# A change to a kernel

A Trainium2 kernel in Tile. Each change is traced through the code before it is run; then its result is given, and at the end why.

## The inputs

From the reference program:

~~~python
kernel_name = 'mk_seq_postln_d2_jaxref_r4_9bc4da'
~~~

The reference program's inputs, by name, type and shape:

~~~text
L0_attn_data: float32 [4, 1024, 1024]
L0_attn_weight: float32 [1024, 1024]
L0_attn_mask: int32 [1024, 1024]
L0_ffn_weight: float32 [1024, 1024]
L0_ffn_bias: float32 [1024]
L0_ffn_lora_A: float32 [3, 16, 1024]
L0_ffn_lora_B: float32 [3, 1024, 16]
L0_ffn_lora_start_indices: int32 [4]
L1_attn_Win: float32 [128, 1024]
L1_attn_bin: float32 [128]
L1_attn_ln1_w: float32 [4, 128]
L1_attn_ln1_b: float32 [4, 128]
L1_attn_phz_re: float32 [4, 128]
L1_attn_phz_im: float32 [4, 128]
L1_attn_lc_re: float32 [4, 128]
L1_attn_lc_im: float32 [4, 128]
L1_attn_sc_lin: float32 [4, 128]
L1_attn_ln2_w: float32 [4, 128]
L1_attn_ln2_b: float32 [4, 128]
L1_attn_W1: float32 [4, 512, 128]
L1_attn_b1: float32 [4, 512]
L1_attn_W2: float32 [4, 128, 512]
L1_attn_b2: float32 [4, 128]
L1_attn_lnl_w: float32 [128]
L1_attn_lnl_b: float32 [128]
L1_attn_Wout: float32 [1024, 128]
L1_attn_bout: float32 [1024]
L1_ffn_W: float32 [1024, 1024]
L1_ffn_b: float32 [1024]
L1_ffn_A: float32 [8, 16, 1024]
L1_ffn_B: float32 [8, 1024, 16]
L1_ffn_router_W: float32 [8, 1024]
L1_ffn_router_b: float32 [8]
~~~

## The kernel

This version passes the check below.

~~~python
from contextlib import ExitStack
from functools import partial
import concourse.bass as bass
import concourse.tile as tile
from concourse import mybir
from concourse._compat import with_exitstack
from concourse.bass import ds
from concourse.masks import make_identity
F32 = mybir.dt.float32
I32 = mybir.dt.int32
AF = mybir.ActivationFunctionType
ALU = mybir.AluOpType
AX = mybir.AxisListType
PSUM = bass.MemoryType.PSUM
P = 128
NB = 4
S = 1024
D = 1024
NT = NB * S // P
TB = S // P
KC = D // P
HF = 512
BLK = 32
N_LORA, R0 = 3, 16
N_EXP, R1 = 8, 16
LORA_SCALE0 = 1.0
LORA_SCALE1 = 2.0
Q_START, Q_STOP = 179, S - 1
DEPTH, DIM, DFF = 4, 128, 512
FC = DFF // P
EPS = 1e-5
U = 512
NU = NB * S // U
HU = U // 2
LAYER = 13
_NAMES = ["ln1_w", "ln1_b", "phz_re", "phz_im", "lc_re", "lc_im", "sc_lin", "ln2_w", "ln2_b", "b2"]
COL = {n: i * DEPTH for i, n in enumerate(_NAMES)}
COL["b1"] = len(_NAMES) * DEPTH
COL["bin"] = COL["b1"] + DEPTH * FC
COL["lnl_w"] = COL["bin"] + 1
COL["lnl_b"] = COL["bin"] + 2
NCOL = COL["bin"] + 3
@with_exitstack
def block_kernel(
    ctx: ExitStack,
    tc: tile.TileContext,
    x_d: bass.AP,
    xT_d: bass.AP,
    w0_d: bass.AP,
    mask_d: bass.AP,
    w1_d: bass.AP,
    bias1_d: bass.AP,
    a1_d: bass.AP,
    b1_d: bass.AP,
    start_d: bass.AP,
    win_d: bass.AP,
    par_d: bass.AP,
    mw1_d: bass.AP,
    mw2_d: bass.AP,
    wout_d: bass.AP,
    bout_d: bass.AP,
    w3_d: bass.AP,
    bias3_d: bass.AP,
    a3_d: bass.AP,
    b3_d: bass.AP,
    rw_d: bass.AP,
    rb_d: bass.AP,
    out_d: bass.AP,
):
    nc = tc.nc
    V, A, G, T = nc.vector, nc.scalar, nc.gpsimd, nc.tensor
    NR0 = N_LORA * R0
    NR1 = N_EXP * R1
    const = ctx.enter_context(tc.tile_pool(name="const", bufs=1))
    small = ctx.enter_context(tc.tile_pool(name="small", bufs=2))
    sb = ctx.enter_context(tc.tile_pool(name="sb", bufs=1))
    def dram(name, shape):
        return tc.dram_tile(shape, F32, name=name)
    a1_s = dram("a1_s", [KC, P, D])
    a3_s = dram("a3_s", [KC, P, D])
    a0q_s = dram("a0q_s", [7, 2, P, 4, HU])
    a1q_s = [dram(f"a1q{b}_s", [7, 2, P, 4, HU]) for b in range(NB)]
    a3q_s = [dram(f"a3q{b}_s", [7, P, 4, HF]) for b in range(NB)]
    lo_s = [dram(f"lo{i}_s", [P, D]) for i in range(4)]
    win_s = dram("win_s", [P, KC, DIM])
    wout_s = dram("wout_s", [P, D])
    bias3_s = dram("bias3_s", [1, D])
    mw_s = [dram(f"mw{l}_s", [P, 2 * DFF]) for l in range(DEPTH)]
    ct_s = [dram(f"ct{l}_s", [P, S]) for l in range(DEPTH)]
    sn_s = [dram(f"sn{l}_s", [P, S]) for l in range(DEPTH)]
    x2_s = [[dram(f"x2_{g}_{i}_s", [P, 2, 4, HU]) for i in range(2)] for g in range(NU)]
    x3_s = [dram(f"x3_{g}_s", [P, 2, 2, 2, 4, P]) for g in range(NU)]
    blocks = const.tile([P, P], F32, name="blocks")
    G.memset(blocks, 0.0)
    for i in range(P // BLK):
        G.memset(blocks[ds(i * BLK, BLK), ds(i * BLK, BLK)], 1.0)
    ident = const.tile([P, P], F32, name="ident")
    make_identity(nc, ident)
    ones = const.tile([P, P], F32, name="ones")
    G.memset(ones, 1.0)
    cen = const.tile([P, P], F32, name="cen")
    V.tensor_scalar(cen, ident, -1.0 / DIM, None, ALU.add)
    avg_d = const.tile([P, 32], F32, name="avg_d")
    G.memset(avg_d, 1.0 / D)
    avg_c = const.tile([P, 32], F32, name="avg_c")
    G.memset(avg_c, 1.0 / DIM)
    eps = const.tile([P, 1], F32, name="eps")
    G.memset(eps, EPS)
    par = const.tile([P, NCOL], F32, name="par")
    nc.sync.dma_start(par, par_d)
    def col(name, i=0):
        return par[:, COL[name] + i : COL[name] + i + 1]
    def cols(name, n=DEPTH):
        return par[:, COL[name] : COL[name] + n]
    rad = const.tile([P, DEPTH], F32, name="rad")
    g1i = const.tile([P, DEPTH], F32, name="g1i")
    g2i = const.tile([P, DEPTH], F32, name="g2i")
    b1c = const.tile([P, DEPTH * FC], F32, name="b1c")
    b2c = const.tile([P, DEPTH], F32, name="b2c")
    binc = const.tile([P, 1], F32, name="binc")
    bias1c = const.tile([P, KC], F32, name="bias1c")
    boutc = const.tile([P, KC], F32, name="boutc")
    csc = const.tile([P, DEPTH, P], F32, name="csc")
    sel = const.tile([P, NB], F32, name="sel")
    own = const.tile([P, N_EXP], F32, name="own")
    rw = const.tile([P, KC, N_EXP], F32, name="rw")
    rb = const.tile([P, N_EXP], F32, name="rb")
    def big(name, shape, tag, bufs):
        return sb.tile(shape, F32, name=name, tag=tag, bufs=bufs)
    def half_tile(name):
        return big(name, [P, U], "act", 8)
    def k8(name, shape):
        return big(name, shape, "k8", 8)
    def whole(name, shape):
        return big(name, shape, "whole", 2)
    def pair(name):
        return big(name, [P, 2, D], "pair", 2)
    def block(name, shape):
        return big(name, shape, "blk", 5)
    def c4(name):
        return big(name, [P, D], "c4", 3)
    stp = ctx.enter_context(tc.tile_pool(name="ps_st", bufs=1, space=PSUM))
    mmp = ctx.enter_context(tc.tile_pool(name="ps_mm", bufs=4, space=PSUM))
    pcp = ctx.enter_context(tc.tile_pool(name="ps_pc", bufs=2, space=PSUM))
    stats = stp.tile([P, 2, HU], F32, name="stats")
    def stat(tag, n):
        return stats[:, ("sd", "sc").index(tag), :n]
    accp = ctx.enter_context(tc.tile_pool(name="ps_acc", bufs=1, space=PSUM))
    def bank():
        return mmp.tile([P, U], F32, name="mm", tag="mm")
    def spot(name):
        return pcp.tile([P, U], F32, name=name, tag="pc")
    def centre_rows(w, n, out=None):
        out = w if out is None else out
        rs = small.tile([P, 1], F32, name="crow", tag="crow", bufs=4)
        k = w.shape[0]
        A.activation(w, w, AF.Identity, accum_out=rs[:k])
        V.tensor_scalar(rs[:k], rs[:k], 1.0 / n, None, ALU.mult)
        V.tensor_scalar(out, w, rs[:k], None, ALU.subtract)
    def rstd_rows(sums, n, avg, tag):
        seg = n // 4
        ps = stat(tag, S // 4)
        for j in range(4):
            T.matmul(
                ps[ds(32 * j, 32), :seg], lhsT=avg, rhs=sums[:, ds(j * seg, seg)],
                start=True, stop=True, tile_position=(0, 32 * j),
            )
        sd = small.tile([P, S // 4], F32, name="sd", tag=tag, bufs=1)
        A.activation(sd[:, :seg], ps[:, :seg], AF.Sqrt, bias=eps)
        V.reciprocal(sd[:, :seg], sd[:, :seg])
        return sd, seg
    def spread(dst, sd, seg):
        for j in range(4):
            G.partition_broadcast(
                dst[:, ds(j * seg, seg)], sd[32 * j : 32 * j + 1, :seg], channels=P
            )
    mark = [None]
    def prep_lora(a_d, b_d, ka, kb, n):
        at = c4("at_raw")
        a = at[:, : KC * n].rearrange("p (c n) -> p c n", n=n)
        nc.sync.dma_start(a, a_d)
        aT = c4("aT")
        for g in range(2):
            tp = spot("aTp")
            for c in range(4):
                T.transpose(tp[:n, ds(c * P, P)], a[:, 4 * g + c, :], ident)
            A.copy(aT[:n, ds(g * HF, HF)], tp[:n, :])
        G.dma_start(lo_s[ka][:n, :], aT[:n, :])
        b = c4("b_raw")
        nc.sync.dma_start(b[:n, :], b_d)
        centre_rows(b[:n, :], D)
        G.dma_start(lo_s[kb][:n, :], b[:n, :])
    prep_lora(a1_d, b1_d, 0, 1, NR0)
    starts = small.tile([P, 4], I32, name="starts", bufs=1)
    nc.sync.dma_start(starts, start_d.partition_broadcast(P))
    startf = small.tile([P, 4], F32, name="startf", bufs=1)
    V.tensor_copy(startf, starts)
    need = small.tile([P, 1], F32, name="need", bufs=1)
    G.memset(need, 2.0)
    for row, n in ((R0, 1), (2 * R0, 2), (64, 0), (64 + R0, 1), (64 + 2 * R0, 2)):
        G.affine_select(
            out=need, in_=need, compare_op=ALU.is_ge, fill=2.0 + n,
            base=row - 1, pattern=[[0, 1]], channel_multiplier=-1,
        )
    for b in range(NB):
        le = small.tile([P, 4], F32, name="le")
        V.tensor_scalar(le, startf, float(b), None, ALU.is_le)
        cnt = small.tile([P, 1], F32, name="cnt")
        V.tensor_reduce(cnt, le, AX.X, ALU.add)
        V.tensor_scalar(
            sel[:, b : b + 1], cnt, need, LORA_SCALE0, ALU.is_equal, ALU.mult
        )
    braw = small.tile([2 * KC, P], F32, name="braw", bufs=1)
    nc.sync.dma_start(braw[:KC, :], bias1_d.rearrange("o (c p) -> (o c) p", p=P))
    nc.sync.dma_start(braw[KC:, :], bout_d.rearrange("o (c p) -> (o c) p", p=P))
    btp = stat("sd", 2 * KC)
    T.transpose(btp, braw, ident[: 2 * KC, : 2 * KC])
    bcol = small.tile([P, 2 * KC], F32, name="bcol", bufs=1)
    V.tensor_copy(bcol, btp)
    def centre_cols(dst, src):
        tot = stat("sd", KC)
        T.matmul(tot, lhsT=ones, rhs=src, start=True, stop=True)
        m = small.tile([P, 1], F32, name="mcol")
        V.tensor_reduce(m, tot, AX.X, ALU.add)
        V.tensor_scalar(m, m, 1.0 / D, None, ALU.mult)
        V.tensor_scalar(dst, src, m, None, ALU.subtract)
    centre_cols(bias1c, bcol[:, :KC])
    SLOTS0 = (0, 5, 4, 1, 6, 2, 3)
    SLOTS1 = (0, 5, 4, 1, 3, 2, 6)
    def left_sums(lo, hi, out, e):
        s1, s2, s3, s4 = out
        e.tensor_tensor(s1, lo[1], hi[1], ALU.add)
        e.tensor_tensor(s2, s1, lo[0], ALU.subtract)
        e.tensor_tensor(s3, lo[0], lo[1], ALU.subtract)
        e.tensor_tensor(s4, hi[0], s2, ALU.subtract)
    def right_sums(lo, hi, out, e):
        t1, t2, t3, t4 = out
        e.tensor_tensor(t1, lo[1], lo[0], ALU.subtract)
        e.tensor_tensor(t2, hi[1], t1, ALU.subtract)
        e.tensor_tensor(t3, hi[1], lo[1], ALU.subtract)
        e.tensor_tensor(t4, hi[0], t2, ALU.subtract)
    def halves(w):
        return [w[:, ds(j * HF, HF)] for j in range(2)]
    def store_operands(q, c, w, s1, s2, s4, dma):
        def put_slot(k, t):
            if len(q.shape) == 5:
                dma(q[k, :, :, c, :].rearrange("o p n -> p o n"),
                    t.rearrange("p (o n) -> p o n", n=HU))
            else:
                dma(q[k, :, c, :], t)
        x, y = halves(w[:, 0, :]), halves(w[:, 1, :])
        for k, t in enumerate((x[0], x[1], y[0], y[1], s1, s2, s4)):
            put_slot(k, t)
    def x_tiles():
        return [k8("xT", [P, U // P, 4, P]) for _ in range(2)]
    xT = x_tiles()
    w0 = [None] * KC
    w0p = []
    first = [bank() for _ in range(4)] + [spot("mm") for _ in range(2)]
    def first_x(c):
        return xT[c // 4][:, :, c % 4, :]
    for n, c in enumerate((0, 4, 1, 5, 2, 6, 3, 7)):
        tag, bufs = (("blk", 5), ("h", 2), ("blk", 5), ("blk", 5))[n % 4]
        mk = sb.tile([P, D], I32, name="mk", tag=tag, bufs=bufs)
        nc.sync.dma_start(mk, mask_d[ds(c * P, P), :])
        if c < 4:
            w0p.append(k8("w0", [P, 2, D]))
        w = w0[c] = w0p[c % 4][:, c // 4, :]
        nc.sync.dma_start(w, w0_d[ds(c * P, P), :])
        nc.sync.dma_start(
            first_x(c), xT_d[ds(0, U // P), :, c, :].rearrange("t p n -> p t n")
        )
        rows = small.tile([P, D // BLK], F32, name="rows", tag="rows")
        V.tensor_reduce(rows, mk.rearrange("p (n j) -> p n j", j=BLK), AX.X, ALU.add)
        sums = stat(("sd", "sc")[n % 2], D // BLK)
        T.matmul(sums, lhsT=blocks, rhs=rows, start=True, stop=True)
        keep = small.tile([P, D // BLK, 1], F32, name="keep", tag="keep")
        V.tensor_scalar(keep.rearrange("p n j -> p (n j)"), sums, 0.0, None, ALU.is_gt)
        w3d = w.rearrange("p (n j) -> p n j", j=BLK)
        V.tensor_tensor(w3d, w3d, keep.to_broadcast([P, D // BLK, BLK]), ALU.mult)
        V.tensor_tensor(w[:, ds(c * P, P)], w[:, ds(c * P, P)], ident, ALU.add)
        centre_rows(w, D)
        for o in range(6):
            T.matmul(
                first[o].rearrange("p (t n) -> p t n", n=P), lhsT=w[:, ds(o * P, P)],
                rhs=first_x(c), start=(n == 0), stop=(n == KC - 1),
            )
    last_pe = [None]
    def in_turn(ins):
        if last_pe[0] is not None:
            tc.add_manual_dep(
                ins.ins, last_pe[0].ins.name,
                mybir.DependencyInfo(
                    mybir.DependencyClass.NoSync, mybir.DependencyReason.DATA
                ),
                reason="dense order",
            )
        last_pe[0] = ins
    def product(ps, lhs, rhs, n):
        for c in range(n):
            ins = T.matmul(ps, lhsT=lhs(c), rhs=rhs(c), start=(c == 0), stop=(c == n - 1))
            if c == 0:
                in_turn(ins)
        return ps
    plan = {}
    taken = {}
    clock = [12]
    def put(at, *pieces):
        plan.setdefault(at, []).extend(pieces)
    def put_in(lo, hi, pieces):
        n, most = len(pieces), 0
        while True:
            free = [k for k in range(lo, hi + 1) for _ in range(most + 1 - taken.get(k, 0))]
            if len(free) >= n:
                break
            most += 1
        for i, piece in enumerate(pieces):
            k = free[i * len(free) // n]
            taken[k] = taken.get(k, 0) + 1
            put(k, piece)
    def tick():
        for piece in plan.pop(clock[0], ()):
            piece()
        clock[0] += 1
    def square_in(z, bias, ssum, start):
        s3 = ssum.rearrange("p (t n) -> p t n", n=HU)
        kw = {} if bias is None else dict(bias=bias)
        if start:
            A.activation(s3, z, AF.Square, **kw)
        else:
            sq = big("sq", [P, U], "sq", 2)
            A.activation(sq.rearrange("p (t n) -> p t n", n=HU), z, AF.Square, **kw)
            V.tensor_tensor(ssum, ssum, sq, ALU.add)
    def norm_rows(ssum):
        rs = big("rs", [P, U], "rs", 2)
        sd, seg = rstd_rows(ssum, U, avg_d, "sd")
        spread(rs, sd, seg)
        return rs
    def z_tiles():
        return [k8("z1", [P, 2, 4, HU]) for _ in range(2)]
    def t_tiles(shape):
        return [k8("tt", [P, 2] + shape) for _ in range(2)]
    def moving(z, t):
        return (z[0][0], t[0][1], t[0][0], t[1][0], z[1][1], z[1][0], t[1][1])
    def t_out(t, cs=None):
        o = [t[0][:, 0], t[0][:, 1], t[1][:, 0], t[1][:, 1]]
        return o if cs is None else [a[:, cs, :] for a in o]
    def project(q, ops, z, after):
        for p in range(2):
            cs = ds(2 * p, 2)
            c11, c12 = z[0][:, 0, cs, :], z[0][:, 1, cs, :]
            c21, c22 = z[1][:, 0, cs, :], z[1][:, 1, cs, :]
            for i in range(7):
                w = block("wq", [P, 4, HU])
                nc.sync.dma_start(w, q[SLOTS0[i], p])
                ps = bank().rearrange("p (o n) -> p o n", n=HU)
                for o in range(2):
                    product(ps[:, o, :], lambda c: w[:, c, ds(o * P, P)], ops[i], 4)
                if i == 0:
                    A.copy(c11, ps)
                elif i == 1:
                    V.tensor_tensor(c21, ps, c11, ALU.add)
                elif i == 2:
                    V.tensor_tensor(c12, ps, c21, ALU.add)
                elif i == 3:
                    V.tensor_tensor(c22, ps, c12, ALU.add)
                    V.tensor_tensor(c21, ps, c21, ALU.add)
                elif i == 4:
                    V.tensor_tensor(c12, ps, c12, ALU.add)
                elif i == 5:
                    V.tensor_tensor(c11, ps, c11, ALU.add)
                    after(p, 0)
                else:
                    V.tensor_tensor(c21, ps, c21, ALU.add)
                    after(p, 1)
                tick()
    def load_x(g):
        x = x_tiles()
        for j in range(2):
            mark[0] = nc.sync.dma_start(
                x[j],
                xT_d[ds(g * (U // P), U // P), :, ds(4 * j, 4), :].rearrange("t p c n -> p t c n"),
            )
        quarter = [[x[j][:, ds(2 * h, 2)] for h in range(2)] for j in range(2)]
        t = t_tiles([2, 4, P])
        right_sums(quarter[0], quarter[1], t_out(t), G)
        return [
            (lambda a: lambda c: a[:, :, c, :])(a) for a in moving(quarter, [[k[:, 0], k[:, 1]] for k in t])
        ]
    def mixed(z, t):
        q = [[z[j][:, h] for h in range(2)] for j in range(2)]
        return [
            (lambda a: lambda c: a[:, c, :])(a) for a in moving(q, [[k[:, 0], k[:, 1]] for k in t])
        ]
    def stage0(ops):
        ssum, z, t = big("ssum", [P, U], "ssum", 2), z_tiles(), t_tiles([4, HU])
        def after(p, j):
            cs = ds(2 * p, 2)
            for c in range(2 * p, 2 * p + 2):
                square_in(z[j][:, :, c, :], None, ssum, p == 0 and j == 0 and c == 0)
            if j:
                right_sums(
                    [z[0][:, h, cs, :] for h in range(2)], [z[1][:, h, cs, :] for h in range(2)],
                    t_out(t, cs), (G, V)[p],
                )
        project(a0q_s, ops, z, after)
        return mixed(z, t), norm_rows(ssum)
    def finish_ln(z, ssum, bias):
        rs = norm_rows(ssum)
        for c in range(KC):
            r = rs if len(z[c].shape) == 2 else rs.rearrange("p (t n) -> p t n", n=HU)
            V.scalar_tensor_tensor(z[c], z[c], bias[:, c : c + 1], r, ALU.add, ALU.mult)
    def stage1(g, ops, rs, q):
        ssum = big("ssum", [P, U], "ssum", 2)
        z = [whole("z2", [P, 2, 4, HU]) for _ in range(2)]
        r4 = rs.rearrange("p (t o n) -> p t o n", o=1, n=HU).to_broadcast([P, 2, 2, HU])
        def after(p, j):
            y = z[j][:, :, ds(2 * p, 2), :]
            V.tensor_tensor(y, y, r4, ALU.mult)
            for c in range(2 * p, 2 * p + 2):
                k = 4 * j + c
                square_in(z[j][:, :, c, :], bias1c[:, k : k + 1], ssum, k == 0)
        project(q, ops, z, after)
        chunks = [z[c // 4][:, :, c % 4, :] for c in range(KC)]
        finish_ln(chunks, ssum, bias1c)
        for j in range(2):
            nc.sync.dma_start(x2_s[g][j], z[j])
        def into():
            if g % 2 == 0:
                hs[g // 2] = big("h", [P, S], "h", 2)
            win = c4("win")
            nc.sync.dma_start(win, win_s.rearrange("p c n -> p (c n)"))
            ps = spot("hp")
            product(
                ps.rearrange("p (t n) -> p t n", n=HU),
                lambda c: win[:, ds(c * DIM, DIM)], lambda c: chunks[c], KC,
            )
            A.activation(hs[g // 2][:, ds((g % 2) * U, U)], ps, AF.Identity, bias=binc)
        return into
    def leave(g):
        st, z = {}, []
        def piece(o):
            if o == 0:
                st["w"] = c4("wout")
                nc.sync.dma_start(st["w"], wout_s)
                st["sum"] = big("ssum", [P, U], "ssum", 2)
            y = half_tile("x3")
            nc.sync.dma_start(
                y.rearrange("p (t n) -> p t n", n=HU), x2_s[g][o // 4][:, :, o % 4, :]
            )
            ps = product(
                spot("mo"), lambda _: st["w"][:, ds(o * P, P)],
                lambda _: hs[g // 2][:, ds((g % 2) * U, U)], 1,
            )
            V.tensor_tensor(y, ps, y, ALU.add)
            square_in(
                y.rearrange("p (t n) -> p t n", n=HU), boutc[:, o : o + 1], st["sum"], o == 0
            )
            z.append(y)
            if o == KC - 1:
                done()
        def done():
            finish_ln(z, st["sum"], boutc)
            if g % 2 == 0:
                qs[g // 2] = small.tile([P, 2, KC], F32, name="qs", tag="qs")
            lo, hi = ((Q_START, U), (0, Q_STOP - U))[g % 2]
            for c in range(KC):
                for i in range(2):
                    nc.sync.dma_start(
                        x3_s[g][:, i, c // 4, :, c % 4, :],
                        z[c][:, ds(i * HU, HU)].rearrange("p (m n) -> p m n", n=P),
                    )
                junk = big("sq", [P, U], "sq", 2)
                A.activation(
                    junk[:, lo:hi], z[c][:, lo:hi], AF.Identity,
                    accum_out=qs[g // 2][:, g % 2, c : c + 1],
                )
        return [partial(piece, o) for o in range(KC)]
    def route(qs):
        q = small.tile([P, KC], F32, name="q", tag="q")
        V.tensor_tensor(q, qs[:, 0, :], qs[:, 1, :], ALU.add)
        V.tensor_scalar(q, q, 1.0 / (Q_STOP - Q_START), None, ALU.mult)
        lg = stat("sd", N_EXP)
        for c in range(KC):
            qr = small.tile([P, P], F32, name="qr", tag="qr")
            V.tensor_scalar(qr, ones, q[:, c : c + 1], None, ALU.mult)
            T.matmul(lg, lhsT=qr, rhs=rw[:, c, :], start=(c == 0), stop=(c == KC - 1))
        e = small.tile([P, N_EXP], F32, name="e", tag="e")
        V.tensor_tensor(e, lg, rb, ALU.add)
        mx = small.tile([P, 1], F32, name="mx", tag="mx")
        V.tensor_reduce(mx, e, AX.X, ALU.max)
        V.tensor_scalar(e, e, mx, None, ALU.subtract)
        A.activation(e, e, AF.Exp)
        tot = small.tile([P, 1], F32, name="tot", tag="tot")
        V.tensor_reduce(tot, e, AX.X, ALU.add)
        V.reciprocal(tot, tot)
        V.tensor_tensor(e, e, own, ALU.mult)
        mine = small.tile([P, 1], F32, name="mine", tag="mine")
        V.tensor_reduce(mine, e, AX.X, ALU.add)
        g = small.tile([P, 1], F32, name="gate", tag="gate")
        V.tensor_scalar(g, mine, tot, LORA_SCALE1, ALU.mult, ALU.mult)
        return g
    def stage3(g, wq, bias3):
        for i in range(2):
            x = [block("x3", [P, 2, 4, P]) for _ in range(2)]
            for j in range(2):
                nc.sync.dma_start(x[j], x3_s[g][:, i, j])
            s12, s4 = (block("s", [P, 2, 4, P]) for _ in range(2))
            left_sums(
                [x[0][:, m] for m in range(2)], [x[1][:, m] for m in range(2)],
                (s12[:, 0], s12[:, 1], x[0][:, 1], s4[:, 0]), G,
            )
            ops = (
                x[0][:, 0], s12[:, 1], s12[:, 0], x[0][:, 1], s4[:, 0], x[1][:, 0], x[1][:, 1]
            )
            z = whole("z4", [P, 2, D])
            (c11, c12), (c21, c22) = (halves(z[:, m, :]) for m in range(2))
            bl, br = halves(bias3)
            st = small.tile([P, 2, 2], F32, name="st4", tag="st4", bufs=4)
            def squares(m, n):
                sq = big("sq", [P, U], "sq", 2)
                A.activation(
                    sq, z[:, m, ds(n * HF, HF)], AF.Square, accum_out=st[:, m, n : n + 1]
                )
            for k in range(7):
                ps = product(bank(), lambda c: ops[k][:, c, :], lambda c: wq[k][:, c, :], 4)
                if k == 0:
                    V.tensor_tensor(c11, ps, bl, ALU.add)
                    V.tensor_tensor(c12, ps, br, ALU.add)
                elif k == 1:
                    V.tensor_tensor(c21, ps, c12, ALU.add)
                elif k == 2:
                    V.tensor_tensor(c12, ps, c21, ALU.add)
                    G.tensor_tensor(c21, c21, bl, ALU.add)
                    G.tensor_tensor(c21, c21, br, ALU.subtract)
                elif k == 3:
                    V.tensor_tensor(c22, ps, c12, ALU.add)
                    squares(1, 1)
                    V.tensor_tensor(c21, ps, c21, ALU.add)
                elif k == 4:
                    V.tensor_tensor(c12, ps, c12, ALU.add)
                    squares(0, 1)
                elif k == 5:
                    V.tensor_tensor(c11, ps, c11, ALU.add)
                    squares(0, 0)
                else:
                    V.tensor_tensor(c21, ps, c21, ALU.add)
                    squares(1, 0)
                tick()
            for m in range(2):
                r = small.tile([P, 1], F32, name="r4", tag="r4", bufs=4)
                V.tensor_scalar(st[:, m, 1:2], st[:, m, 1:2], 1.0 / D, EPS, ALU.mult, ALU.add)
                A.activation(r, st[:, m, 0:1], AF.Sqrt, bias=st[:, m, 1:2], scale=1.0 / D)
                V.reciprocal(r, r)
                V.tensor_scalar(z[:, m, :], z[:, m, :], r, None, ALU.mult)
                nc.sync.dma_start(out_d[ds(g * U + (2 * i + m) * P, P), :], z[:, m, :])
    def merge(w_of, ka, kb, n, gate, sums, q, dma):
        st = {}
        at = (0, 64) if n <= 64 else (0, 0)
        def start():
            st["a"], st["b"] = aT, b = c4("aT"), c4("b")
            for k in sorted(set(at)):
                nc.sync.dma_start(aT[ds(k, n), :], lo_s[ka][:n, :])
                nc.sync.dma_start(b[ds(k, n), :], lo_s[kb][:n, :])
                V.tensor_scalar(b[ds(k, n), :], b[ds(k, n), :], gate(k), None, ALU.mult)
        def add(c, i, js):
            if "a" not in st:
                start()
            if c not in st:
                st[c] = w_of(c)
            for j in js:
                k = at[j]
                ps = product(
                    spot("mg"), lambda _: st["a"][ds(k, n), ds((4 * i + c) * P, P)],
                    lambda _: st["b"][ds(k, n), ds(j * HF, HF)], 1,
                )
                w = st[c][:, i, ds(j * HF, HF)]
                V.tensor_tensor(w, w, ps, ALU.add)
            if i and 1 in js:
                w = st[c]
                s1, s2, s4 = (half_tile("s") for _ in range(3))
                x = halves(w[:, 0, :])
                sums(x, halves(w[:, 1, :]), (s1, s2, x[1], s4), V)
                store_operands(q, c, w, s1, s2, s4, dma)
        if n <= 64:
            return [partial(add, c, i, (0, 1)) for c in range(4) for i in range(2)]
        return [partial(add, c, i, (j,)) for c in range(4) for i in range(2) for j in range(2)]
    def reload(src, c):
        w = pair("w")
        for i in range(2):
            nc.sync.dma_start(w[:, i, :], src[4 * i + c])
        return w
    def channel_rs(h):
        sq = big("csq", [P, S], "t", 2)
        A.activation(sq, h, AF.Square)
        sd, seg = rstd_rows(sq, S, avg_c, "sc")
        rs = big("crs", [P, S], "t", 2)
        spread(rs, sd, seg)
        return rs
    def sequence(b, at):
        st = {}
        def first(l):
            st["ct"], st["sn"] = ct, sn = big("ct", [P, S], "ct", 1), big("sn", [P, S], "sn", 1)
            nc.sync.dma_start(ct, ct_s[l])
            nc.sync.dma_start(sn, sn_s[l])
            st["mw"] = big("mw", [P, 2 * DFF], "mw", 1)
            nc.sync.dma_start(st["mw"], mw_s[l])
            y = channel_rs(hs[b])
            V.tensor_tensor(y, hs[b], y, ALU.mult)
            A.activation(y, y, AF.Silu, bias=col("ln1_b", l), scale=col("ln1_w", l))
            st["u"] = u = big("u", [P, S], "t", 2)
            decay = rad[:, l : l + 1].to_broadcast([P, S])
            V.tensor_tensor(u, ct, y, ALU.mult)
            V.tensor_tensor_scan(u, decay, u, g1i[:, l : l + 1], ALU.mult, ALU.add)
            V.tensor_tensor(y, sn, y, ALU.mult)
            V.tensor_tensor_scan(y, decay, y, g2i[:, l : l + 1], ALU.mult, ALU.add)
            V.tensor_tensor(u, ct, u, ALU.mult)
            V.tensor_tensor(y, sn, y, ALU.mult)
            V.tensor_tensor(u, u, y, ALU.add)
        def convolved(l):
            for j in range(2):
                js = ds(j * HF, HF)
                cv = spot("cv")
                T.matmul(cv, lhsT=csc[:, l, :], rhs=st["u"][:, js], start=True, stop=True)
                V.tensor_tensor(hs[b][:, js], hs[b][:, js], cv, ALU.add)
        def second(l):
            st["y"] = y = channel_rs(hs[b])
            V.tensor_tensor(y, hs[b], y, ALU.mult)
        def forward(l, step):
            mw, items = st["mw"], range(2 * FC)
            for n in items[2 * step - 2 : 2 * step] if step else ():
                j, f = divmod(n, FC)
                if f == 0:
                    st["o"] = accp.tile([P, HF], F32, name="o2", tag="o2")
                T.matmul(
                    st["o"], lhsT=mw[:, ds(DFF + f * DIM, DIM)], rhs=st[n],
                    start=(f == 0), stop=(f == FC - 1),
                )
                if f == FC - 1:
                    hj = hs[b][:, ds(j * HF, HF)]
                    V.scalar_tensor_tensor(hj, st["o"], b2c[:, l : l + 1], hj, ALU.add, ALU.add)
            for n in items[2 * step : 2 * step + 2]:
                j, f = divmod(n, FC)
                a = spot("a_ps")
                T.matmul(
                    a, lhsT=mw[:, ds(f * P, P)], rhs=st["y"][:, ds(j * HF, HF)],
                    start=True, stop=True,
                )
                st[n] = s = big("a_sb", [P, HF], "a_sb", 4)
                A.activation(s, a, AF.Silu, bias=b1c[:, l * FC + f : l * FC + f + 1])
        def final():
            y = channel_rs(hs[b])
            V.tensor_tensor(hs[b], hs[b], y, ALU.mult)
        for l in range(DEPTH):
            base = int(at + LAYER * l)
            put(base, partial(first, l))
            put(base + 5, partial(convolved, l))
            put(base + 6, partial(second, l))
            for step in range(FC + 1):
                put(base + 8 + step, partial(forward, l, step))
            for k in (5, 8, 9, 10, 11, 12):
                taken[base + k] = taken.get(base + k, 0) + 1
        put(int(at + LAYER * DEPTH), final)
    hs, qs = {}, {}
    def adapt1(b, w_of=None, dma=nc.sync.dma_start):
        return merge(
            w_of or partial(reload, a1_s), 0, 1, NR0, lambda k: sel[ds(k, NR0), b : b + 1],
            left_sums, a1q_s[b], dma,
        )
    def adapt3(b):
        return merge(
            partial(reload, a3_s), 2, 3, NR1, lambda k: route(qs[b]),
            right_sums, a3q_s[b], nc.sync.dma_start,
        )
    def after_final(b):
        return 56 * (b + 1) + 5 + LAYER * DEPTH + 2
    for b in range(NB):
        sequence(b, 56 * (b + 1) + 5)
    for g in range(NU):
        at = 28 * g + 31
        taken[at] = taken.get(at, 0) + 1
    for b in range(NB):
        if b:
            put_in(56 * b - 12, 56 * b + 6, adapt1(b))
        at = after_final(b)
        put_in(at, at + (23, 15)[b == 3], leave(2 * b) + leave(2 * b + 1))
        put_in(*((at + 25, at + 41) if b < 3 else (299, 306)), adapt3(b))
    ssum0 = big("ssum", [P, U], "ssum", 2)
    z1, t1 = z_tiles(), t_tiles([4, HU])
    def evict0(o, ps):
        z = z1[o // 4][:, :, o % 4, :]
        A.copy(z, ps.rearrange("p (t n) -> p t n", n=HU))
        square_in(z, None, ssum0, o == 0)
    for o in range(6):
        evict0(o, first[o])
    def prep_weight(dst, src, c, tile_of):
        w = tile_of("w")
        for i in range(2):
            k, wi = 4 * i + c, w[:, i, :]
            mark[0] = nc.sync.dma_start(wi, src[ds(k * P, P), :])
            V.tensor_tensor(wi[:, ds(k * P, P)], wi[:, ds(k * P, P)], ident, ALU.add)
            centre_rows(wi, D)
            G.dma_start(dst[k], wi)
        return w
    w1p = [
        prep_weight(a1_s, w1_d, c, pair if c < 2 else lambda n: whole(n, [P, 2, D]))
        for c in range(4)
    ]
    pieces = adapt1(0, lambda c: w1p[c], G.dma_start)
    for o in (6, 7):
        ps = bank()
        product(
            ps.rearrange("p (t n) -> p t n", n=P), lambda c: w0[c][:, ds(o * P, P)], first_x, KC
        )
        evict0(o, ps)
        for piece in pieces[4 * (o - 6) : 4 * (o - 5)]:
            piece()
        clock[0] += 1
    quarter = [[z1[j][:, h] for h in range(2)] for j in range(2)]
    right_sums(quarter[0], quarter[1], t_out(t1), V)
    rs1 = norm_rows(ssum0)
    win = c4("win_raw")
    win3 = win.rearrange("p (c n) -> p c n", n=DIM)
    nc.sync.dma_start(win3, win_d)
    wr = small.tile([P, KC, 1], F32, name="wr", bufs=1)
    V.tensor_reduce(wr.rearrange("p c o -> p (c o)"), win3, AX.X, ALU.add)
    V.tensor_scalar(wr, wr, 1.0 / DIM, None, ALU.mult)
    V.tensor_tensor(win3, win3, wr.to_broadcast([P, KC, DIM]), ALU.subtract)
    G.dma_start(win_s, win3)
    for dst, src, n in ((binc, cols("bin", 1), 1), (b2c, cols("b2"), DEPTH)):
        cp = stat("sd", DEPTH)
        T.matmul(cp[:, :n], lhsT=cen, rhs=src, start=True, stop=True)
        V.tensor_copy(dst, cp[:, :n])
    for c in range(4):
        w = w0p[c]
        x = halves(w[:, 0, :])
        s1, s2, s4 = (half_tile("s") for _ in range(3))
        left_sums(x, halves(w[:, 1, :]), (s1, s2, x[1], s4), G)
        store_operands(a0q_s, c, w, s1, s2, s4, G.dma_start)
    def enter(g, ops, rs):
        put(28 * g + 31, stage1(g, ops, rs, a1q_s[g // 2]))
    nxt = load_x(1)
    enter(0, mixed(z1, t1), rs1)
    with tc.issue_after(mark[0].ins):
        for l in range(DEPTH):
            V.tensor_scalar(csc[:, l, :], cen, col("sc_lin", l), None, ALU.mult)
            mw = c4("mw_raw")
            nc.sync.dma_start(mw[:, :DFF], mw1_d[l])
            bp = stat("sd", FC)
            for f in range(FC):
                T.matmul(
                    bp[:, f : f + 1], lhsT=mw[:, ds(f * P, P)], rhs=col("ln2_b", l),
                    start=True, stop=True,
                )
            V.tensor_tensor(
                b1c[:, ds(l * FC, FC)], par[:, ds(COL["b1"] + l * FC, FC)], bp, ALU.add
            )
            V.tensor_scalar(mw[:, :DFF], mw[:, :DFF], col("ln2_w", l), None, ALU.mult)
            m2 = mw[:, DFF:].rearrange("p (f n) -> p f n", n=DIM)
            nc.sync.dma_start(m2, mw2_d[l])
            mr = small.tile([P, FC, 1], F32, name="mr")
            V.tensor_reduce(mr.rearrange("p f o -> p (f o)"), m2, AX.X, ALU.add)
            V.tensor_scalar(mr, mr, 1.0 / DIM, None, ALU.mult)
            V.tensor_tensor(m2, m2, mr.to_broadcast([P, FC, DIM]), ALU.subtract)
            G.dma_start(mw_s[l], mw)
        wo = c4("wout_raw")
        nc.sync.dma_start(wo, wout_d)
        op = stat("sd", KC)
        for c in range(KC):
            T.matmul(
                op[:, c : c + 1], lhsT=wo[:, ds(c * P, P)], rhs=col("lnl_b"),
                start=True, stop=True,
            )
        V.tensor_tensor(bcol[:, KC:], bcol[:, KC:], op, ALU.add)
        centre_cols(boutc, bcol[:, KC:])
        V.tensor_scalar(wo, wo, col("lnl_w"), None, ALU.mult)
        centre_rows(wo, D)
        G.dma_start(wout_s, wo)
        NLV = 10
        pc = small.tile([P, NLV, DEPTH], F32, name="pc", bufs=1)
        ps = small.tile([P, NLV, DEPTH], F32, name="ps", bufs=1)
        def new(tag, bufs=None):
            return small.tile([P, DEPTH], F32, name=tag, tag=tag, bufs=bufs)
        re, im = cols("phz_re"), cols("phz_im")
        m, t0, t1 = new("m", 1), new("t0"), new("t1")
        V.tensor_scalar(t0, re, -1.0, None, ALU.mult)
        V.tensor_tensor(m, re, t0, ALU.max)
        V.tensor_tensor(m, m, im, ALU.max)
        V.tensor_scalar(t1, im, -1.0, None, ALU.mult)
        V.tensor_tensor(m, m, t1, ALU.max)
        ms, a, b = new("ms", 1), new("a", 1), new("b", 1)
        V.tensor_scalar(ms, m, 1e-30, None, ALU.max)
        V.reciprocal(ms, ms)
        V.tensor_tensor(a, re, ms, ALU.mult)
        V.tensor_tensor(b, im, ms, ALU.mult)
        def sumsq(dst, u, v):
            w = new("sq4")
            V.tensor_tensor(dst, u, u, ALU.mult)
            V.tensor_tensor(w, v, v, ALU.mult)
            V.tensor_tensor(dst, dst, w, ALU.add)
        q, z, nrm, inv = new("q4", 1), new("z", 1), new("nrm", 1), new("inv", 1)
        sumsq(q, a, b)
        V.tensor_scalar(z, q, 1e-20, None, ALU.is_lt)
        V.tensor_tensor(a, a, z, ALU.add)
        V.tensor_tensor(q, q, z, ALU.add)
        A.activation(nrm, q, AF.Sqrt)
        V.reciprocal(inv, nrm)
        V.tensor_tensor(inv, inv, q, ALU.mult)
        V.tensor_tensor(nrm, nrm, inv, ALU.add)
        V.tensor_scalar(nrm, nrm, 0.5, None, ALU.mult)
        V.reciprocal(inv, nrm)
        V.tensor_tensor(pc[:, 0, :], a, inv, ALU.mult)
        V.tensor_tensor(ps[:, 0, :], b, inv, ALU.mult)
        V.tensor_tensor(nrm, nrm, m, ALU.mult)
        A.activation(rad, nrm, AF.Tanh)
        def unit(c, s):
            f = new("f")
            sumsq(f, c, s)
            V.tensor_scalar(f, f, -0.5, 1.5, ALU.mult, ALU.add)
            V.tensor_tensor(c, c, f, ALU.mult)
            V.tensor_tensor(s, s, f, ALU.mult)
        unit(pc[:, 0, :], ps[:, 0, :])
        for k in range(1, NLV):
            c0, s0, c1, s1 = pc[:, k - 1, :], ps[:, k - 1, :], pc[:, k, :], ps[:, k, :]
            w, v = new("w"), new("v")
            V.tensor_tensor(w, s0, s0, ALU.mult)
            V.tensor_tensor(v, c0, c0, ALU.mult)
            V.tensor_tensor(c1, v, w, ALU.subtract)
            V.scalar_tensor_tensor(s1, c0, 2.0, s0, ALU.mult, ALU.mult)
            unit(c1, s1)
        w, v = new("w"), new("v")
        V.tensor_tensor(w, pc[:, 0, :], cols("lc_re"), ALU.mult)
        V.tensor_tensor(v, ps[:, 0, :], cols("lc_im"), ALU.mult)
        V.tensor_tensor(g1i, w, v, ALU.subtract)
        w, v = new("w"), new("v")
        V.tensor_tensor(w, pc[:, 0, :], cols("lc_im"), ALU.mult)
        V.tensor_tensor(v, ps[:, 0, :], cols("lc_re"), ALU.mult)
        V.tensor_tensor(w, w, v, ALU.add)
        V.tensor_scalar(g2i, w, -1.0, None, ALU.mult)
        for l in range(DEPTH):
            ct, sn = big("ct", [P, S], "ct", 1), big("sn", [P, S], "sn", 1)
            V.memset(ct[:, 0:1], 1.0)
            V.memset(sn[:, 0:1], 0.0)
            for k in range(NLV):
                n = 1 << k
                ck, sk = pc[:, k, l : l + 1], ps[:, k, l : l + 1]
                lo, hi = ds(0, n), ds(n, n)
                w1t = big("w1t", [P, S], "t", 2)
                V.tensor_scalar(w1t[:, :n], sn[:, lo], sk, None, ALU.mult)
                V.scalar_tensor_tensor(
                    ct[:, hi], ct[:, lo], ck, w1t[:, :n], ALU.mult, ALU.subtract
                )
                w2t = big("w2t", [P, S], "t", 2)
                V.tensor_scalar(w2t[:, :n], ct[:, lo], sk, None, ALU.mult)
                V.scalar_tensor_tensor(
                    sn[:, hi], sn[:, lo], ck, w2t[:, :n], ALU.mult, ALU.add
                )
            G.dma_start(ct_s[l], ct)
            G.dma_start(sn_s[l], sn)
        G.memset(own, 1.0)
        G.affine_select(
            out=own, in_=own, compare_op=ALU.is_ge, fill=0.0,
            base=0, pattern=[[-R1, N_EXP]], channel_multiplier=1,
        )
        G.affine_select(
            out=own, in_=own, compare_op=ALU.is_ge, fill=0.0,
            base=R1 - 1, pattern=[[R1, N_EXP]], channel_multiplier=-1,
        )
        nc.sync.dma_start(rw, rw_d)
        nc.sync.dma_start(rb, rb_d.partition_broadcast(P))
    ops, rs = stage0(nxt)
    nxt = load_x(2)
    enter(1, ops, rs)
    with tc.issue_after(mark[0].ins):
        prep_lora(a3_d, b3_d, 2, 3, NR1)
        b3r = c4("b3r")[:1, :]
        nc.sync.dma_start(b3r, bias3_d)
        centre_rows(b3r, D)
        G.dma_start(bias3_s, b3r)
        for c in range(4):
            prep_weight(a3_s, w3_d, c, pair)
    for g in range(2, NU):
        ops, rs = stage0(nxt)
        if g + 1 < NU:
            nxt = load_x(g + 1)
        enter(g, ops, rs)
    bias3 = big("bias3", [P, D], "bias3", 1)
    nc.sync.dma_start(bias3, bias3_s.partition_broadcast(P))
    for g in range(NU):
        if g % 2 == 0:
            wq = []
            for k in range(7):
                w = k8("w3q", [P, 4, HF])
                nc.sync.dma_start(w, a3q_s[g // 2][SLOTS1[k]])
                wq.append(w)
        stage3(g, wq, bias3)
    assert not plan
def _layout(inputs):
    import numpy as np
    g = {k: np.asarray(v) for k, v in inputs.items()}
    def chunked(w):
        return w.reshape(w.shape[0], KC, P).transpose(2, 1, 0)
    x = g["L0_attn_data"].reshape(NB * S, D)
    p = {k[len("L1_attn_"):]: v for k, v in g.items() if k.startswith("L1_attn_")}
    par = [p[n].T for n in _NAMES]
    par.append(p["b1"].reshape(DEPTH * FC, P).T)
    par += [p[n].reshape(DIM, 1) for n in ("bin", "lnl_w", "lnl_b")]
    arrays = {
        "x": x,
        "xT": x.reshape(NT, P, KC, P).transpose(0, 3, 2, 1),
        "w0": g["L0_attn_weight"].T,
        "mask": g["L0_attn_mask"].T,
        "w1": g["L0_ffn_weight"].T,
        "bias1": g["L0_ffn_bias"].reshape(1, D),
        "a1": chunked(g["L0_ffn_lora_A"].reshape(N_LORA * R0, D)),
        "b1": g["L0_ffn_lora_B"].transpose(0, 2, 1).reshape(N_LORA * R0, D),
        "starts": g["L0_ffn_lora_start_indices"].reshape(1, 4),
        "win": chunked(p["Win"]),
        "par": np.concatenate(par, axis=1),
        "mw1": p["W1"].transpose(0, 2, 1),
        "mw2": p["W2"].reshape(DEPTH, DIM, FC, P).transpose(0, 3, 2, 1),
        "wout": p["Wout"].T,
        "bout": p["bout"].reshape(1, D),
        "w3": g["L1_ffn_W"].T,
        "bias3": g["L1_ffn_b"].reshape(1, D),
        "a3": chunked(g["L1_ffn_A"].reshape(N_EXP * R1, D)),
        "b3": g["L1_ffn_B"].transpose(0, 2, 1).reshape(N_EXP * R1, D),
        "rw": chunked(g["L1_ffn_router_W"]),
        "rb": g["L1_ffn_router_b"].reshape(1, N_EXP),
    }
    return {f"in_{k}_dram": np.ascontiguousarray(v) for k, v in arrays.items()}
def kernel(**inputs):
    import concourse.bacc as _bacc
    from concourse.bass_utils import run_bass_kernel_spmd as _run
    nc = _bacc.Bacc("TRN2", target_bir_lowering=False, num_devices=1)
    arrays = _layout(inputs)
    args = [
        nc.dram_tensor(n, a.shape, mybir.dt.from_np(a.dtype), kind="ExternalInput").ap()
        for n, a in arrays.items()
    ]
    args.append(nc.dram_tensor("out_0_dram", (NB * S, D), F32, kind="ExternalOutput").ap())
    with tile.TileContext(nc) as tc:
        block_kernel(tc, *args)
    r = _run(nc, [arrays], core_ids=[0])
    return r.results[0]["out_0_dram"].reshape(NB, S, D)
~~~

## The check

Each version is built for the chip and then run in the instruction-level simulator with its race detector on. The run must end, and the outputs must be finite and agree with the reference within bounds. A version can fail by a data race, a semaphore race, a deadlock, NaN or inf, wrong values, a read of memory that it has not written, or a refusal by the build. The simulator fills memory that was never written with NaN and refuses most reads of bytes that still belong to an earlier tile. Tile gives a tile its slot at its first write; tiles of one tag take their slots in the order in which the code first writes them, while other ready work may be reordered; a deadlock over slots is found when the kernel is built.

## Change 1, to the kernel above

~~~diff
--- before.py
+++ after.py
@@ -138,7 +138,9 @@
     def block(name, shape):
         return big(name, shape, "blk", 5)
     def c4(name):
-        return big(name, [P, D], "c4", 3)
+        return big(name, [P, D], "c4", 2)
+    def rank(name):
+        return big(name, [P, D], "rank", 2)
     stp = ctx.enter_context(tc.tile_pool(name="ps_st", bufs=1, space=PSUM))
     mmp = ctx.enter_context(tc.tile_pool(name="ps_mm", bufs=4, space=PSUM))
     pcp = ctx.enter_context(tc.tile_pool(name="ps_pc", bufs=2, space=PSUM))
@@ -176,10 +178,10 @@
             )
     mark = [None]
     def prep_lora(a_d, b_d, ka, kb, n):
-        at = c4("at_raw")
+        at = rank("at_raw")
         a = at[:, : KC * n].rearrange("p (c n) -> p c n", n=n)
         nc.sync.dma_start(a, a_d)
-        aT = c4("aT")
+        aT = rank("aT")
         for g in range(2):
             tp = spot("aTp")
             for c in range(4):
@@ -430,7 +432,7 @@
                 hs[g // 2] = big("h", [P, S], "h", 2)
             win = c4("win")
             nc.sync.dma_start(win, win_s.rearrange("p c n -> p (c n)"))
-            ps = spot("hp")
+            ps = bank()
             product(
                 ps.rearrange("p (t n) -> p t n", n=HU),
                 lambda c: win[:, ds(c * DIM, DIM)], lambda c: chunks[c], KC,
@@ -449,7 +451,7 @@
                 y.rearrange("p (t n) -> p t n", n=HU), x2_s[g][o // 4][:, :, o % 4, :]
             )
             ps = product(
-                spot("mo"), lambda _: st["w"][:, ds(o * P, P)],
+                bank(), lambda _: st["w"][:, ds(o * P, P)],
                 lambda _: hs[g // 2][:, ds((g % 2) * U, U)], 1,
             )
             V.tensor_tensor(y, ps, y, ALU.add)
@@ -558,7 +560,7 @@
         st = {}
         at = (0, 64) if n <= 64 else (0, 0)
         def start():
-            st["a"], st["b"] = aT, b = c4("aT"), c4("b")
+            st["a"], st["b"] = aT, b = rank("aT"), rank("b")
             for k in sorted(set(at)):
                 nc.sync.dma_start(aT[ds(k, n), :], lo_s[ka][:n, :])
                 nc.sync.dma_start(b[ds(k, n), :], lo_s[kb][:n, :])
@@ -571,7 +573,7 @@
             for j in js:
                 k = at[j]
                 ps = product(
-                    spot("mg"), lambda _: st["a"][ds(k, n), ds((4 * i + c) * P, P)],
+                    bank(), lambda _: st["a"][ds(k, n), ds((4 * i + c) * P, P)],
                     lambda _: st["b"][ds(k, n), ds(j * HF, HF)], 1,
                 )
                 w = st[c][:, i, ds(j * HF, HF)]
@@ -667,24 +669,28 @@
             w_of or partial(reload, a1_s), 0, 1, NR0, lambda k: sel[ds(k, NR0), b : b + 1],
             left_sums, a1q_s[b], dma,
         )
-    def adapt3(b):
-        return merge(
-            partial(reload, a3_s), 2, 3, NR1, lambda k: route(qs[b]),
+    def adapt3(b, lo, hi):
+        gate = {}
+        def weigh():
+            gate[0] = route(qs[b])
+        put(lo, weigh)
+        put_in(lo + 3, hi, merge(
+            partial(reload, a3_s), 2, 3, NR1, lambda k: gate[0],
             right_sums, a3q_s[b], nc.sync.dma_start,
-        )
+        ))
     def after_final(b):
-        return 56 * (b + 1) + 5 + LAYER * DEPTH + 2
+        return 56 * (b + 1) + 7 + LAYER * DEPTH + 2
     for b in range(NB):
-        sequence(b, 56 * (b + 1) + 5)
+        sequence(b, 56 * (b + 1) + 7)
     for g in range(NU):
-        at = 28 * g + 31
+        at = 28 * g + 33
         taken[at] = taken.get(at, 0) + 1
     for b in range(NB):
         if b:
-            put_in(56 * b - 12, 56 * b + 6, adapt1(b))
+            put_in(56 * b - 4, 56 * b + 8, adapt1(b))
         at = after_final(b)
         put_in(at, at + (23, 15)[b == 3], leave(2 * b) + leave(2 * b + 1))
-        put_in(*((at + 25, at + 41) if b < 3 else (299, 306)), adapt3(b))
+        adapt3(b, *((at + 25, at + 45) if b < 3 else (299, 307)))
     ssum0 = big("ssum", [P, U], "ssum", 2)
     z1, t1 = z_tiles(), t_tiles([4, HU])
     def evict0(o, ps):
@@ -706,7 +712,7 @@
         prep_weight(a1_s, w1_d, c, pair if c < 2 else lambda n: whole(n, [P, 2, D]))
         for c in range(4)
     ]
-    pieces = adapt1(0, lambda c: w1p[c], G.dma_start)
+    pieces = adapt1(0, lambda c: w1p[c], A.dma_start)
     for o in (6, 7):
         ps = bank()
         product(
@@ -736,16 +742,17 @@
         x = halves(w[:, 0, :])
         s1, s2, s4 = (half_tile("s") for _ in range(3))
         left_sums(x, halves(w[:, 1, :]), (s1, s2, x[1], s4), G)
-        store_operands(a0q_s, c, w, s1, s2, s4, G.dma_start)
+        store_operands(a0q_s, c, w, s1, s2, s4, A.dma_start)
     def enter(g, ops, rs):
-        put(28 * g + 31, stage1(g, ops, rs, a1q_s[g // 2]))
-    nxt = load_x(1)
-    enter(0, mixed(z1, t1), rs1)
-    with tc.issue_after(mark[0].ins):
-        for l in range(DEPTH):
+        put(28 * g + 33, stage1(g, ops, rs, a1q_s[g // 2]))
+    def mw_prep(l):
+        def load():
             V.tensor_scalar(csc[:, l, :], cen, col("sc_lin", l), None, ALU.mult)
-            mw = c4("mw_raw")
+            st["mw"] = mw = c4("mw_raw")
             nc.sync.dma_start(mw[:, :DFF], mw1_d[l])
+            nc.sync.dma_start(mw[:, DFF:].rearrange("p (f n) -> p f n", n=DIM), mw2_d[l])
+        def work():
+            mw = st["mw"]
             bp = stat("sd", FC)
             for f in range(FC):
                 T.matmul(
@@ -757,25 +764,33 @@
             )
             V.tensor_scalar(mw[:, :DFF], mw[:, :DFF], col("ln2_w", l), None, ALU.mult)
             m2 = mw[:, DFF:].rearrange("p (f n) -> p f n", n=DIM)
-            nc.sync.dma_start(m2, mw2_d[l])
             mr = small.tile([P, FC, 1], F32, name="mr")
             V.tensor_reduce(mr.rearrange("p f o -> p (f o)"), m2, AX.X, ALU.add)
             V.tensor_scalar(mr, mr, 1.0 / DIM, None, ALU.mult)
             V.tensor_tensor(m2, m2, mr.to_broadcast([P, FC, DIM]), ALU.subtract)
             G.dma_start(mw_s[l], mw)
-        wo = c4("wout_raw")
-        nc.sync.dma_start(wo, wout_d)
-        op = stat("sd", KC)
-        for c in range(KC):
-            T.matmul(
-                op[:, c : c + 1], lhsT=wo[:, ds(c * P, P)], rhs=col("lnl_b"),
-                start=True, stop=True,
-            )
-        V.tensor_tensor(bcol[:, KC:], bcol[:, KC:], op, ALU.add)
-        centre_cols(boutc, bcol[:, KC:])
-        V.tensor_scalar(wo, wo, col("lnl_w"), None, ALU.mult)
-        centre_rows(wo, D)
-        G.dma_start(wout_s, wo)
+        st = {}
+        return load, work
+    def wout_prep():
+        def load():
+            st["wo"] = wo = c4("wout_raw")
+            nc.sync.dma_start(wo, wout_d)
+        def work():
+            wo = st["wo"]
+            op = stat("sd", KC)
+            for c in range(KC):
+                T.matmul(
+                    op[:, c : c + 1], lhsT=wo[:, ds(c * P, P)], rhs=col("lnl_b"),
+                    start=True, stop=True,
+                )
+            V.tensor_tensor(bcol[:, KC:], bcol[:, KC:], op, ALU.add)
+            centre_cols(boutc, bcol[:, KC:])
+            V.tensor_scalar(wo, wo, col("lnl_w"), None, ALU.mult)
+            centre_rows(wo, D)
+            G.dma_start(wout_s, wo)
+        st = {}
+        return load, work
+    def tables():
         NLV = 10
         pc = small.tile([P, NLV, DEPTH], F32, name="pc", bufs=1)
         ps = small.tile([P, NLV, DEPTH], F32, name="ps", bufs=1)
@@ -868,23 +883,30 @@
         )
         nc.sync.dma_start(rw, rw_d)
         nc.sync.dma_start(rb, rb_d.partition_broadcast(P))
-    ops, rs = stage0(nxt)
-    nxt = load_x(2)
-    enter(1, ops, rs)
-    with tc.issue_after(mark[0].ins):
+    def last_prep():
         prep_lora(a3_d, b3_d, 2, 3, NR1)
         b3r = c4("b3r")[:1, :]
         nc.sync.dma_start(b3r, bias3_d)
         centre_rows(b3r, D)
         G.dma_start(bias3_s, b3r)
-        for c in range(4):
-            prep_weight(a3_s, w3_d, c, pair)
+    for n, (load, work) in enumerate([mw_prep(l) for l in range(DEPTH)] + [wout_prep()]):
+        put(24 + 4 * n, load)
+        put(28 + 4 * n, work)
+    put(27, tables)
+    put(68, last_prep)
+    for c in range(4):
+        put(72 + 5 * c, partial(prep_weight, a3_s, w3_d, c, pair))
+    nxt = load_x(1)
+    enter(0, mixed(z1, t1), rs1)
+    ops, rs = stage0(nxt)
+    nxt = load_x(2)
+    enter(1, ops, rs)
     for g in range(2, NU):
         ops, rs = stage0(nxt)
         if g + 1 < NU:
             nxt = load_x(g + 1)
         enter(g, ops, rs)
-    bias3 = big("bias3", [P, D], "bias3", 1)
+    bias3 = c4("bias3")
     nc.sync.dma_start(bias3, bias3_s.partition_broadcast(P))
     for g in range(NU):
         if g % 2 == 0:
~~~

### Trace

1. The hunks, in order.
 - `c4` goes from 3 to 2 slots; the new tag `rank` has 2 slots of [P, D].
 - `prep_lora` and `merge.start` take `at_raw`, `aT` and `b` from `rank`; `b_raw` stays in `c4`.
 - `into`, `leave` and `merge` take PSUM from `bank()` (tag mm, 4) instead of `spot` (tag pc, 2).
 - `adapt3` now calls `route` in its own piece at `lo`; merge pieces start at `lo + 3`.
 - Sequences, `after_final` and `into` move by +2; `adapt1` and `adapt3` windows move.
 - Some DRAM stores go to the ACT queue.
 - Weight preparation becomes pieces at ticks 24 to 44, tables at 27, `last_prep` at 68, `prep_weight` at 72 to 87.
 - `bias3` leaves its own tag (1 slot) for `c4`.

2. Space. A [P, D] fp32 tile is 4 KiB per partition. Before: c4 12 + bias3 4 = 16 KiB. After: c4 8 + rank 8 = 16 KiB. No growth. PSUM stays 1 + 4 + 2 + 1 = 8 banks.

3. Clock. `clock = [12]`, the loop over o = 6, 7 adds 2, so 14. `enter(0, ...)` evaluates `stage1` at once, 14 ticks: 14..27. Each later g takes `stage0` plus `stage1`, 28 ticks: g=1 is 28..55, g=7 is 196..223. Stage 3 starts at 224 with 14 ticks per g, ending at 335. Do all puts lie ahead of the clock? The preparation puts (first at 24) are made at clock 14. `into(g)` is put at 28g+33 when the clock is 28g+28. Closed.

4. Preparation pieces. At 28 the list holds work of l=0, then load of l=1, since n=0 appends first. The c4 order is mw0 (24), mw1 (28), mw2 (32), win (33), mw3 (36), wo (40). Does mw2 find a slot? Work 0 at 28 precedes it. win takes mw1's slot after work 1 at 32; mw3 comes after work 2 at 36; wo comes after both work 2 and `into(0)`. The `mw_s` stores end at 40 and their first reader, `first(0)`, is at 63. `tables` at 27 writes `rad`, `g1i` and `ct_s` before 63. Each closure binds its own `st` before returning. The names `t1`, `z` and `ps` are local to `tables`, so `mixed(z1, t1)` still sees the outer tiles. Closed.

5. PSUM moves. `first` holds 4 mm and 2 pc banks, but `evict0` for o = 0..5 is written before the later `bank()` calls. In `project` the bank is read before `tick()`, so a piece's bank follows in code order; `in_turn` uses that same order. Every moved product is evacuated by ACT or VectorE in the same piece, both of which the Trainium skill's PSUM page allows to read PSUM. Closed.

6. rank. Users: prep_lora(a1), adapt1(0), adapt1(1) in 52..64, last_prep at 68, adapt1(2) in 108..120, adapt3(0) in 145..162, adapt1(3) in 164..176, adapt3(1) in 201..218, adapt3(2) in 257..274, adapt3(3) in 302..307. No two windows overlap. Two slots suffice.

7. ACT queue for stores. The stores write the same DRAM tiles `a1q_s[0]` and `a0q_s`, which the sync queue later reads. The Trainium skill's DMA page says that a dependent DMA needs the first one's completion semaphore, whatever the queue; Tile tracks these DRAM tiles and emits that wait. Plain fp32 copies without cast are legal there. Closed.

8. `bias3 = c4("bias3")`. It is first written at clock 224, and every `stage3` reads it (`bl, br = halves(bias3)`) through g=7, whose first half starts at 322 and second at 329. So one of two c4 slots is held through nearly all of stage 3. Which c4 tiles come after 224? `win` of `into(7)` at 28·7+33 = 229, and `wout` of leave(4)..leave(7). Each `wout` is held from piece o=0 through o=7. Can two of these be live at once?

9. Placement of leave(4). after_final(2) = 56·3+7+52+2 = 229, so `put_in(229, 252, 16 pieces)`. Taken ticks in that range: 229 from `at = 28 * g + 33` with g=7. Sequence 3 has bases 231 and 244, which give 236, 239, 240, 241, 242, 243 and 249, 252. Sequence 2's last base is 214, reaching 226 only; adapt3(1) ends by 218. That is 9 taken of 24, leaving 15 free, fewer than 16, so `most` becomes 1. The free list has one copy of each taken tick and two of the others, 30 + 9 = 39: 229, 230, 230, 231, 231, and so on. Piece 0 takes free[0] = 229; piece 1 takes free[39//16 = 2] = 230.

10. Order inside tick 229. The leave pieces are appended during setup; `into(7)` is appended when `enter(7, ...)` runs, at clock 224. So `plan[229]` runs leave(4) piece 0 first, then `into(7)`. The c4 first writes are therefore bias3 (224), wout(4) (229), win(7) (229).

11. Follow win(7). Its DMA needs a c4 slot. One is bias3, freed only after stage 3's last read. The other is wout(4), freed only after `st["w"][:, ds(o * P, P)]` has been read for o = 1..7. Those reads are products from tick 230 onward. `product` calls `in_turn` on its first matmul, which adds a dependency on the previous product's first matmul. The product of `into(7)` precedes piece 1's product in that chain, as well as stage 3's remaining ones. That product reads `win[:, ds(c * DIM, DIM)]`, so it waits for win's DMA, which waits for the slot. Could another order escape? First writes within a tag follow code order, and `in_turn` fixes the matmuls; no schedule breaks the cycle.

12. Did earlier overlaps survive? At 117 leave(0) and win(3) meet, but bias3 does not exist yet: wout and win fill the two slots, `into(3)` finishes, and win's slot goes on. The case at 173 (leave(2), win(5)) is the same. Only the group at 229 has bias3 present.

13. `route` for b=3. Window 285..300, no tick taken there (sequence 3 ends its taken ticks at 282), so piece i is at 285+i and the last one at 300. `weigh` is at 299. Are `qs[3]` columns of leave(7) written by then? `done()` of leave(7) runs in its piece o=7 at 300, so `V.tensor_tensor(q, qs[:, 0, :], qs[:, 1, :], ALU.add)` reads `qs[:, 1, :]` before any write. This is a second real fault, a read of unwritten bytes. The gates of b = 0..2 are placed 25 ticks after their window starts, beyond its 23, and close.

14. Ranking. The slot cycle of step 11 is certain on every schedule and appears while the kernel is built. The unwritten read of step 13 needs a run of the simulator, which is not reached. The forecast is a deadlock over the c4 slots between bias3, wout(4) and win(7).

Verdict before the run: it deadlocks (chance of passing: 3 in 100).

### Result

The version deadlocked.

~~~text
DeadlockException: Deadlock detected!
Tile win_7235 (needed by I-7236, InstDMACopy from kernel.py::434) is waiting for a slot of tag 'c4' of pool 'sb' (bufs=2); all of that tag's slots are held by bias3_7112, wout_7226.
Tile x3_7560 (needed by I-7561, InstDMACopy from kernel.py::450) is waiting for a slot of tag 'act' of pool 'sb' (bufs=8); all of that tag's slots are held by x3_7229, x3_7255, x3_7324, x3_7346, x3_7363, x3_7379, x3_7424, x3_7463.
Tile ct_7632 (needed by I-7634, InstDMACopy from kernel.py::606) is waiting for a slot of tag 'ct' (without tag= or offset=, a tile's tag is its name) of pool 'sb' (bufs=1); all of that tag's slots are held by ct_7294.
Tile sn_7633 (needed by I-7635, InstDMACopy from kernel.py::607) is waiting for a slot of tag 'sn' (without tag= or offset=, a tile's tag is its name) of pool 'sb' (bufs=1); all of that tag's slots are held by sn_7295.
Tile w3q_7875 (needed by I-7876, InstDMACopy from kernel.py::916) is waiting for a slot of tag 'k8' of pool 'sb' (bufs=8); all of that tag's slots are held by w3q_7114, w3q_7116, w3q_7118, w3q_7120, w3q_7122, w3q_7124, w3q_7126, w3q_7873.
Tile z4_7138 (needed by I-7145, InstTensorTensor from kernel.py::530) is waiting for a slot of tag 'whole' of pool 'sb' (bufs=2); all of that tag's slots are held by z2_6734, z2_6735.
Tile w_8238 (needed by I-8239, InstDMACopy from kernel.py::593) is waiting for a slot of tag 'pair' of pool 'sb' (bufs=2); all of that tag's slots are held by w_8065, w_8139.
Tile aT_9159 (needed by I-9161, InstDMACopy from kernel.py::565) is waiting for a slot of tag 'rank' of pool 'sb' (bufs=2); all of that tag's slots are held by aT_8060, b_8061.
Tile mw_7636 (needed by I-7637, InstDMACopy from kernel.py::609) is waiting for a slot of tag 'mw' (without tag= or offset=, a tile's tag is its name) of pool 'sb' (bufs=1); all of that tag's slots are held by mw_7298.
[cut]
~~~

## Trying a fix

Step 11 found the c4 cycle of win_7235, bias3_7112 and wout_7226. The message shows a second cycle on the same piece: z4_7138 waits for tag whole, held by z2_6734 and z2_6735 until `into(7)` reads them. At tick 229 that product follows stage 3's products k = 0 to 5 in `in_turn`. Products 0 to 3 fill the four mm banks, and k = 4 needs k = 0 evacuated into z4. Moving `into` to `28 * g + 33` set off both. With `c4` at two slots, z4 in `whole` and the output from `bank()`, `into(7)` must come before wout(4) and take at most the fourth bank, hence tick 226 at the latest, after k = 2; shifting only leave(4) leaves the second cycle. Step 13's unwritten read also stands: leave(7) must end before `weigh` at 299. The message is cut.

~~~diff
--- before.py
+++ after.py
@@ -684,5 +684,5 @@
         sequence(b, 56 * (b + 1) + 7)
     for g in range(NU):
-        at = 28 * g + 33
+        at = 28 * g + (33, 30)[g == NU - 1]
         taken[at] = taken.get(at, 0) + 1
     for b in range(NB):
@@ -690,5 +690,5 @@
             put_in(56 * b - 4, 56 * b + 8, adapt1(b))
         at = after_final(b)
-        put_in(at, at + (23, 15)[b == 3], leave(2 * b) + leave(2 * b + 1))
+        put_in(at, at + (23, 13)[b == 3], leave(2 * b) + leave(2 * b + 1))
         adapt3(b, *((at + 25, at + 45) if b < 3 else (299, 307)))
     ssum0 = big("ssum", [P, U], "ssum", 2)
@@ -745,5 +745,5 @@
         store_operands(a0q_s, c, w, s1, s2, s4, A.dma_start)
     def enter(g, ops, rs):
-        put(28 * g + 33, stage1(g, ops, rs, a1q_s[g // 2]))
+        put(28 * g + (33, 30)[g == NU - 1], stage1(g, ops, rs, a1q_s[g // 2]))
     def mw_prep(l):
         def load():
~~~

At 226 `into(7)` takes the free c4 slot and the fourth mm bank, so z2 is released before k = 3 needs a bank; wout(4) follows at 229. The 16 pieces of leave(4) and leave(5) then fit 16 free ticks, ending at 251, before `weigh` at 254. The last window becomes 285 to 298, with two ticks doubled, so `qs[3]` is complete at 299. No space is added. The remaining risk is another hidden fault in stage 3. Chance of passing: 84 in 100.

The patched version passed the check.

The run confirms that the three hunks together pass; none was run alone, and the patched version was not run on a chip. The cause's "set off both" is false: before the change `into(7)` and leave(4) already shared tick 227, so the c4 cycle comes from bias3 in a two-slot `c4`. The patch cures the faults for the check. It gives up the later tick for `into(7)` and two ticks of the last leave window.

## Why change 1 failed

The rule is the code's `in_turn` chain with tag slots granted in code order: a tile that a product reads must get its slot without waiting for a later product. At the shared tick 227 of the original, either three `c4` slots or a separate `bias3` tag was enough, and that kernel had both.

The second rule is the same for PSUM: the products ahead of the one that frees a slot must fit the banks that can be had before it. The original kept it with no bank to spare, since `into(7)` followed only four of stage 3's products, k = 0 to 3, and took its output from `spot`. Moving it past k = 4 breaks this whichever tag its output has; by the code, taking its output from `bank()` at 227 would break it too, as a fifth bank.

The third fault is one of code order: `weigh` reads `qs[3]`, so it must be traced after the last leave(7) piece. The original ended that window at 298, ahead of the gate at 299.

On a chip. The build stops while the instructions are being ordered, so no program exists and nothing reaches a chip.

The trace in hindsight. The forecast of a deadlock was right, and steps 8 to 11 decided it. Step 5's "Closed" is false: it checked bank order and evacuation, but not that the eviction of stage 3's products waits for `whole` slots held until `into(7)`. Step 13's fault stands from the code but was not run. The patched version lacks it, as its last leave(7) piece is at 298. No step rested on left-out lines.

To carry over. When tiles share a tag or pieces move to later ticks, list which long-lived tiles hold the slots at each tick, and count the products that a forced matmul order puts before the one that frees them against the PSUM banks.
